# A change to a kernel

A Trainium2 kernel in raw Bass. Each change is traced through the code before it is run; then its result is given, and at the end why.

## The inputs

From the reference program:

~~~python
kernel_name = 'mk_gnn_preln_d4_gnn_r64_d5b215'
~~~

The reference program's inputs, by name, type and shape:

~~~text
x: float32 [100000, 64]
src: int32 [50000]
dst: int32 [50000]
edge_attr_32: float32 [50000, 32]
edge_weight: float32 [50000]
L0_gnn_ln_gamma: float32 [64]
L0_gnn_ln_beta: float32 [64]
L0_gnn_cheb_w: float32 [3, 64, 64]
L0_gnn_cheb_b: float32 [64]
L0_gnn_gat_w: float32 [64, 256]
L0_gnn_att_src: float32 [4, 64]
L0_gnn_att_dst: float32 [4, 64]
L0_gnn_gat_b: float32 [64]
L1_gnn_W1n: float32 [64, 128]
L1_gnn_b1n: float32 [128]
L1_gnn_W2n: float32 [128, 64]
L1_gnn_b2n: float32 [64]
L1_gnn_W1e: float32 [32, 64]
L1_gnn_b1e: float32 [64]
L1_gnn_W2e: float32 [64, 64]
L1_gnn_b2e: float32 [64]
L1_gnn_res_w: float32 [1]
L1_gnn_dp_scale: float32 [1]
L1_gnn_gamma: float32 [64]
L1_gnn_beta: float32 [64]
L2_gnn_W: float32 [64, 64]
L2_gnn_b: float32 [64]
L3_gnn_W: float32 [64, 128]
L3_gnn_b: float32 [64]
L3_gnn_gamma: float32 [64]
L3_gnn_beta: float32 [64]
~~~

## The kernel

This version passes the check below. Parts that the changes do not touch are left out, as marked.

~~~python
from contextlib import ExitStack
import concourse.bass as bass
from concourse import mybir
ALU = mybir.AluOpType
ACT = mybir.ActivationFunctionType
F32 = mybir.dt.float32
I32 = mybir.dt.int32
BF16 = mybir.dt.bfloat16
F16 = mybir.dt.float16
U8 = mybir.dt.uint8
AX_X = mybir.AxisListType.X
P = 128
C = 64
S = 8
G_ROWS = P * S
HALF = G_ROWS // 2
EDGES, NODES = 50000, 100000
GROUPS = -(-EDGES // G_ROWS)
EP = GROUPS * G_ROWS
NODE_GROUPS = -(-NODES // G_ROWS)
NP_ = NODE_GROUPS * G_ROWS
# ... lines 22 to 30 stand in the diff
PARTS = 3
CHUNK = EP // P
ALPHAS = 2 * HEADS + 1
EXCHANGES = (HEADS, HEADS, HEADS, HEADS + 1, HEADS)
BN_STEPS = 10
ODD_EVEN = (16 * ((GROUPS + 1) // 2), 16 * (GROUPS // 2))
RING = 4
HOT_RING = 16
FIRST_TILES = 96
def of_slot(r, n):
    return (n - r + RING - 1) // RING
def take_turns(stages):
    due = [(0, k, gen) for k, gen in enumerate(stages)]
    while due:
        due.sort(key=lambda x: x[:2])
        t, k, gen = due.pop(0)
        nxt = next(gen, None)
        if nxt is not None:
            assert nxt >= t, (nxt, t)
            due.append((nxt, k, gen))
def ring_loop(eng, n, *lags, lead=0, ring=RING):
    k_max = max(len(lags) + 1, lead)
    assert n > k_max + ring
    def step(group_of):
        started = []
        for k, stages in enumerate(lags):
            at = group_of(k)
            if at is not None:
                started += [s for s in (f(*at) for f in stages) if s is not None]
        take_turns(started)
    def fixed(s):
        def at(k):
            g = s - k
            return (g // ring, g % ring, g) if 0 <= g < n else None
        step(at)
    for s in range(k_max):
        fixed(s)
    turns = (n - k_max) // ring
    with eng.Fori(0, turns) as i:
        for q in range(ring):
            def at(k):
                off = k_max + q - k
                return i + off // ring, off % ring, i * ring + off
            step(at)
    for s in range(k_max + ring * turns, n + len(lags) - 1):
        fixed(s)
def hold(eng, sem, value):
    if not (isinstance(value, int) and value < 1):
        eng.wait_ge(sem, value)
        eng.sem_inc(HELD[0], 1)
def after(eng, sem, value):
    if not (isinstance(value, int) and value < 1):
        eng.wait_ge(sem, value)
def of_group(x, g):
    return x[:, bass.ds(g, 1)].rearrange("p a s -> p (a s)")
def half_turns(i, r):
    return i * 2 + r // 2
HELD = [None]
class Norm:
    def __init__(self, sem, t, name, per=1, small=None):
        self.per = per
        self.step, self.centred, self.squared, self.varied, self.rooted = (
            sem(f"{name}_{n}") for n in ("dve_step", "centred", "squared", "variance", "rooted"))
        self.xc, self.sq = t(name + "_xc", [P, S, C])[:], t(name + "_sq", [P, S, C])[:]
        self.sum, self.var, self.sd, self.rstd = (t(f"{name}_{n}", [P, S])[:] for n in ("sum", "var", "sd", "rstd"))
        if small is not None:
            self.sum, self.rstd = small[:, 0:S], small[:, S:2 * S]
    def dve(self, nc, dve, g, k, x, t=0):
        n = g * self.per + k
        yield t
        nc.vector.reduce_sum(self.sum, x, AX_X).then_inc(self.step, 1)
        yield t + 2
        dve.wait_ge(self.step, n * 3 + 1)
        nc.vector.scalar_tensor_tensor(out=self.xc, in0=spread(self.sum), scalar=-1.0 / C, in1=x, op0=ALU.mult,
                                       op1=ALU.add).then_inc(self.centred, 1)
        yield t + 4
        dve.wait_ge(self.squared, n + 1)
        nc.vector.reduce_sum(self.var, self.sq, AX_X).then_inc(self.step, 1)
        yield t + 5
        dve.wait_ge(self.step, n * 3 + 2)
        nc.vector.tensor_scalar(self.var, self.var, 1.0 / C, EPS, ALU.mult, ALU.add).then_inc(self.varied, 1)
        yield t + 7
        dve.wait_ge(self.rooted, n + 1)
# ... lines 114 to 116 left out
    def act(self, nc, act, g, k, t=0):
# ... lines 118 to 123 left out
        nc.scalar.activation(self.sd, self.var, ACT.Sqrt).then_inc(self.rooted, 1)
class NormScaled:
    def __init__(self, sem, t, name):
        self.step, self.centred, self.squared, self.varied, self.rooted, self.scaled = (
            sem(f"{name}_{n}") for n in ("dve_step", "centred", "squared", "variance", "rooted", "scaled"))
        self.xc, self.sq = t(name + "_xc", [P, 2, S, C])[:], t(name + "_sq", [P, S, C])[:]
        self.sum, self.var, self.sd, self.rstd = (t(f"{name}_{n}", [P, S])[:] for n in ("sum", "var", "sd", "rstd"))
    def dve(self, nc, dve, g, r, x, t=0):
# ... lines 132 to 145 left out
        dve.wait_ge(self.rooted, g + 1)
        nc.vector.reciprocal(self.rstd, self.sd).then_inc(self.step, 1)
    def act(self, nc, act, g, r, out, func, freed, t=0):
# ... lines 149 to 153 left out
        nc.scalar.activation(self.sd, self.var, ACT.Sqrt).then_inc(self.rooted, 1)
# ... lines 155 to 160 left out
class NormTwice:
    def __init__(self, sem, t, name, small=None):
        self.summed, self.step, self.centred, self.relu, self.squared, self.varied, self.rooted = (
            sem(f"{name}_{n}") for n in ("summed", "dve_step", "centred", "relu", "squared", "variance", "rooted"))
# ... lines 165 to 180 left out
    def scale(self, nc, dve, g, ticks=(5, 7, 8, 9, 11, 12)):
# ... lines 182 to 198 left out
        dve.wait_ge(self.rooted, g + 1)
# ... lines 200 to 210 left out
    def root(self, nc, act, g, tick=10):
        yield tick
        act.wait_ge(self.varied, g + 1)
        nc.scalar.activation(self.sd, self.var, ACT.Sqrt).then_inc(self.rooted, 1)
# ... lines 215 to 223 left out
def transpose_pairs(nc, out, rows, W):
    flat = rows.rearrange("p s c -> p (s c)")
    for n in range(S // 2):
        last = nc.tensor.transpose(out[:, P * n:P * n + P], flat[:, P * n:P * n + P], W.ident[:])
    return last
def transpose_back(nc, out, columns, W):
    for n in range(S):
        last = nc.tensor.transpose(out[:, C * n:C * n + C], columns[:, slot_cols(n)], W.ident[0:C, 0:C])
# ... lines 232 to 234 left out
        last = nc.tensor.matmul(out[:, HALF * h:HALF * h + HALF], weights[:, h], paired, start=True, stop=True)
# ... lines 236 to 241 left out
def sum_transposed(nc, out, parts, W, n):
    k = parts[0].shape[0]
    for q in range(n):
        at = slice(P * q, P * q + P) if n < S else slot_cols(q)
        for j in (0, 1):
            last = nc.tensor.matmul(out[:, k * q:k * q + k], parts[j][:, at], W.ident[0:k, 0:k],
# ... lines 248 to 251 left out
def spread(v, c=C):
    return v.unsqueeze(2).to_broadcast([P, S, c])
def along(v):
    return v.unsqueeze(1).to_broadcast([P, S, C])
class Bufs:
    pass
def build(nc, A, out):
    ctx = ExitStack()
    with ctx:
# ... lines 261 to 268 left out
        bank = lambda n, k=1: ps[:, 512 * n:512 * (n + k)]
        D = Bufs()
        D.xd, D.hs = (dram("d_" + name, (EP, C)) for name in ("xd", "hs"))
        D.sums1 = dram("d_sums1", (EP, C + 1))
        D.h, D.x1 = (dram("d_" + name, (EP + NP_, C)) for name in ("h", "x1"))
        D.x23 = dram("d_x23", (2 * EP + NP_, C))
        D.hd, D.x1d, D.x2d, D.x3d = D.h[0:EP], D.x1[0:EP], D.x23[0:EP], D.x23[EP + NP_:2 * EP + NP_]
        D.h_lone, D.x1_lone, D.x2_lone = (a[EP:EP + NP_] for a in (D.h, D.x1, D.x23))
        D.ext = dram("d_ext", (NP_, C + 2))
        D.dinv, D.pos = dram("d_dinv", (NP_, 1)), dram("d_pos", (NP_, 1), I32)
        D.ls, D.ls2 = (dram("d_" + name, (GROUPS, P, S), I32) for name in ("ls", "ls2"))
        D.same = dram("d_same", (1, EP), U8)
        D.final_idx = dram("d_final_idx", (GROUPS, P, S), I32)
        D.et = dram("d_et", (C, EP))
        D.pd = dram("d_pd", (C, EP))
        D.hh = dram("d_hh", (C, EP))
        D.att_s = dram("d_att_s", (HEADS, EP))
        D.att_d = dram("d_att_d", (2 * HEADS, EP))
        D.alpha = dram("d_alpha", (ALPHAS, EP))
        grp = lambda a: a.rearrange("(g p s) c -> g p s c", p=P, s=S)
        cols = lambda a: a.rearrange("f (g e) -> g f e", e=G_ROWS)
        W = Bufs()
        W.ident = sb("ident", [P, P])
        W.w02 = sb("w02", [P, P])
        W.w1 = sb("w1", [C, C])
        W.w2x2 = sb("w2x2", [C, C])
        W.gmean = sb("gmean", [P, P])
        W.gatw = sb("gatw", [P, 2, C])
        W.att = sb("att", [C, 2, HEADS])
        W.att_half = sb("att_half", [P, 2, HEADS])
        W.w1n = sb("w1n", [P, 2, P])
        W.w2n = sb("w2n", [P, C])
        W.w1e = sb("w1e", [2 * EDIM, P])
        W.w2e = sb("w2e", [P, P])
        W.l2w = sb("l2w", [P, 2, C])
        W.l3b = sb("l3b", [P, 2, C])
        W.l3ab = sb("l3ab", [P, 2, C])
        W.vecs = sb("vecs", [P, 16])
        VEC = ("cheb_b", "gat_b", "b1n", "b1e", "ln_gamma", "ln_beta", "b2n", "b2e", "dp", "res", "l2b",
               "l3b", "bn_gamma", "bn_beta")
        W.slanted = sb("slanted", [P, 2, 4])
# ... lines 310 to 312 left out
        W.rows = sb("rowvecs", [P, 4, C])
        W.idsE = sb("idsE", [P, 2 * GROUPS, S], I32)
        srcE, dstE = W.idsE[:, 0:GROUPS], W.idsE[:, GROUPS:2 * GROUPS]
        W.countE = sb("countE", [P, GROUPS, S])
        lastE = sb("lastE", [P, GROUPS, S])
        W.finE = sb("finE", [P, GROUPS, S], I32)
        W.posE = sb("posE", [P, GROUPS, S], I32)
        ewE = sb("ewE", [P, GROUPS, S])
        wE = sb("wE", [P, GROUPS, S])
        W.wdE = sb("wdE", [P, GROUPS, S])
        W.loneE = sb("loneE", [P, GROUPS, S], I32)
# ... lines 324 to 333 left out
        W.col, W.ewE, W.wE, W.same, W.lastE = col, ewE, wE, same, lastE
        W.cm, W.w02c, W.cm0, W.cm1, W.gamma1 = (sb(n, [P, P]) for n in ("cm", "w02c", "cm0", "cm1", "gamma1"))
        W.b2e_dp = sb("b2e_dp", [P, 1])
        W.base_b, W.base_slanted = sb("base_b", [P, 1]), sb("base_slanted", [P, 2])
        W.cm0b, W.w1cb, W.w2cb = (sb(n, [C + 1, C]) for n in ("cm0b", "w1cb", "w2cb"))
        W.ones_row, W.beta_rows = sb("ones_row", [1, P]), sb("beta_rows", [1, 2, P // C * 4, C])
        phase(degrees, W, D, bank, srcE, dstE, ewE)
        phase(fold_norms, W, D, bank)
        phase(lone_nodes, W, D, bank)
        phase(first_propagation, W, D, bank)
        phase(second_propagation, W, D, bank)
        with ExitStack() as kept:
            def sm(name, shape):
                return kept.enter_context(nc.sbuf_tensor("sm_" + name, shape, F32))
            M = Bufs()
            M.prev, M.nxt, M.last, M.fm, M.rm, M.gate, M.ones = (
                sm(n, [P, CHUNK]) for n in ("prev", "next", "last", "fm", "rm", "gate", "ones"))
            M.ad = sm("ad", [P, 2 * HEADS, CHUNK])
            M.back, M.own = (sm(n, [P, HEADS, CHUNK]) for n in ("back", "own"))
            phase(attention_sources, W, D, bank, M)
            phase(attention_weights, W, D, bank, M)
        phase(attention_sums, W, D, bank)
        phase(gated_messages, W, D, bank)
        phase(relu_messages, W, D, bank, out)
        stats = sb("bn_stats", [C, 2 * GROUPS * 6])
        phase(edge_convolution, W, D, bank, stats)
        phase(finish_rows, W, D, bank, out, stats)
def load_weights(sp, A, W, parts, loaded):
    col = W.col
    gw2, chw, attb, l3a = parts
    n = [0]
    def ld(o, i):
        n[0] += 16
        sp.dma_start(o, i).then_inc(loaded, 16)
    for h in (0, 1):
        lanes = slice(C * h, C * h + C)
        ld(gw2[lanes], A["L0_gnn_gat_w"].rearrange("k (h f) -> k h f", h=HEADS))
        ld(chw[lanes], A["L0_gnn_cheb_w"].rearrange("k i o -> i k o"))
        ld(W.w1n[lanes, h, :], A["L1_gnn_W1n"])
        ld(W.l2w[lanes, h, :], A["L2_gnn_W"])
        ld(W.l3b[lanes, h, :], A["l3_wt"][C:2 * C, :])
        ld(l3a[lanes], A["l3_wt"][0:C, :])
        for name, key in (("ln_gamma", "L0_gnn_ln_gamma"), ("ln_beta", "L0_gnn_ln_beta"),
                          ("cheb_b", "L0_gnn_cheb_b"), ("gat_b", "L0_gnn_gat_b"),
                          ("b2n", "L1_gnn_b2n"), ("b1e", "L1_gnn_b1e"), ("b2e", "L1_gnn_b2e"),
                          ("l2b", "L2_gnn_b"), ("l3b", "L3_gnn_b"),
                          ("bn_gamma", "L3_gnn_gamma"), ("bn_beta", "L3_gnn_beta")):
            ld(col[name][lanes], A[key].rearrange("(c a) -> c a", a=1))
    ld(col["b1n"], A["L1_gnn_b1n"].rearrange("(c a) -> c a", a=1))
    ld(col["dp"], A["L1_gnn_dp_scale"].rearrange("(c a) -> c a", a=1).to_broadcast([P, 1]))
    ld(col["res"], A["L1_gnn_res_w"].rearrange("(c a) -> c a", a=1).to_broadcast([P, 1]))
    ld(W.w1[:], A["L0_gnn_cheb_w"][1])
    ld(W.w2x2[:], A["L0_gnn_cheb_w"][2])
    for q in (0, 1):
        ld(W.gatw[C * q:C * q + C], A["L0_gnn_gat_w"].rearrange("k (a b f) -> b k a f", a=2, b=2)[q])
    for q, key in enumerate(("L0_gnn_att_src", "L0_gnn_att_dst")):
        ld(attb[:, q], A[key].unsqueeze(0).to_broadcast([C, HEADS, C]))
    ld(W.w2n[:], A["L1_gnn_W2n"])
    for h in (0, 1):
        ld(W.w1e[EDIM * h:EDIM * h + EDIM, C * h:C * h + C], A["L1_gnn_W1e"])
        ld(W.w2e[C * h:C * h + C, C * h:C * h + C], A["L1_gnn_W2e"])
    for q, key in enumerate(("L0_gnn_ln_gamma", "L0_gnn_ln_beta", "L1_gnn_gamma", "L1_gnn_beta")):
        ld(W.rows[:, q], A[key].unsqueeze(0).to_broadcast([P, C]))
    return n[0]
def degrees(nc, A, sem, W, D, bank, srcE, dstE, ewE):
    ctx = ExitStack()
    with ctx:
        t = lambda n, sh, dt=F32: ctx.enter_context(nc.sbuf_tensor(n, sh, dt))
        gw2 = t("gw2", [P, HEADS, C])
        chw = t("chw", [P, 3, C])
        attb = t("attb", [C, 2, HEADS, C])
        prod = t("attprod", [C, 2, HEADS, C])
        l3a = t("l3a", [P, C])
        dnE = t("dnE", [P, GROUPS, S], I32)
        idx0 = t("finidx", [P, GROUPS, S])
        line = t("dst_by_line", [P, 2, CHUNK], I32)
        alike = t("alike", [P, CHUNK], U8)
        hiS, loS, rem = (t(n, [P, GROUPS, S]) for n in ("hiS", "loS", "rem"))
        tmpI = t("tmpI", [P, GROUPS, S], I32)
        part = t("part", [P, GROUPS, S])
        vals = t("vals", [P, GROUPS, S, PARTS], BF16)
        iota_i = t("iota_i", [P, LO], I32)
        iota_hi = t("iota_hi", [P, P], BF16)
        iota_lo = t("iota_lo", [P, LO], F16)
# ... lines 418 to 434 stand in the diff
        with nc.Block() as block:
            @block.sync
            def _(sp):
                sp.dma_start(srcE, A["src_part"]).then_inc(src_in, 16)
                sp.dma_start(ewE[:], A["ew_part"]).then_inc(src_in, 16)
                sp.dma_start(dstE, A["dst_part"]).then_inc(dst_in, 16)
                sp.dma_start(dnE[:], A["next_part"]).then_inc(dst_in, 16)
                for q in (0, 1):
                    sp.dma_start(line[:, q], A["dst_line"][:, q:q + EP].rearrange("a (p n) -> p (a n)", p=P)
                                 ).then_inc(line_in, 16)
                sp.wait_ge(filled, 1)
                sp.dma_start(D.pos.rearrange("(p e) a -> p (e a)", p=P), nowhere[:]).then_inc(places_set, 16)
                sp.wait_ge(cleared, 1)
                loads.append(load_weights(sp, A, W, (gw2, chw, attb, l3a), weights_in))
                sp.wait_ge(alike_done, 1)
                sp.dma_start(D.same.rearrange("a (p n) -> p (a n)", p=P), alike[:]).then_inc(line_st, 16)
                sp.wait_ge(fin_done, 1)
# ... lines 452 to 459 stand in the diff
            @block.gpsimd
            def _(pool):
                nc.gpsimd.iota(iota_i[:], pattern=[[1, LO]], base=0, channel_multiplier=0)
                nc.gpsimd.memset(zero[:], 0.0).then_inc(iotas, 1)
                nc.gpsimd.memset(nowhere[:], int(NOWHERE)).then_inc(filled, 1)
                nc.gpsimd.iota(W.posE[:], pattern=[[G_ROWS, GROUPS], [1, S]], base=0, channel_multiplier=S
                               ).then_inc(pos_ready, 1)
                for x in (W.w02, W.w1e, W.w2e, W.gmean, W.w1n, W.l2w, W.l3b, W.l3ab, W.att_half, W.vecs):
                    last = nc.gpsimd.memset(x[:], 0.0)
                last.then_inc(cleared, 1)
                nc.gpsimd.memset(W.ident[:], 0.0).then_inc(cleared, 1)
                pool.wait_ge(cleared, 2)
                nc.gpsimd.affine_select(out=W.ident[:], in_=W.ident[:], compare_op=ALU.not_equal, fill=1.0,
                                        base=0, pattern=[[-1, P]], channel_multiplier=1).then_inc(cleared, 1)
                pool.wait_ge(places_set, 16)
                def scatter(i, r, g):
                    hold(pool, placed, g + 1)
                    hold(pool, products, (g - 3) * S + HOT_RING)
                    for q in range(S):
                        nc.gpsimd.indirect_dma_start(
                            out=D.pos, out_offset=bass.IndirectOffsetOnAxis(ap=near[:, r, q:q + 1], axis=0),
                            in_=at[:, r, q:q + 1], in_offset=None, bounds_check=NP_ - 1, oob_is_err=False
                        ).then_inc(landed[r], 16)
                ring_loop(pool, GROUPS, [scatter], lead=4)
                for r in range(RING):
                    pool.wait_ge(landed[r], 128 * of_slot(r, GROUPS))
            @block.vector
            def _(dve):
                n = [0]
                def done(ins):
                    n[0] += 1
                    ins.then_inc(dstep, 1)
                def wait():
                    dve.wait_ge(dstep, n[0])
                dve.wait_ge(dst_in, 32)
                done(nc.vector.tensor_tensor(W.lastE[:], dstE, dnE[:], ALU.not_equal))
                wait()
                done(nc.vector.tensor_scalar(idx0[:], W.lastE[:], -NOWHERE, NOWHERE, ALU.mult, ALU.add))
# ... lines 498 to 511 stand in the diff
                    wait()
                    if k < PARTS - 1:
                        done(nc.vector.tensor_copy(part[:], vals[:, :, :, k]))
                        wait()
                        done(nc.vector.tensor_tensor(rem[:], rem[:], part[:], ALU.subtract))
                dve.wait_ge(iotas, 1)
                done(nc.vector.tensor_copy(iota_hi[:], iota_i[:, 0:P]))
                done(nc.vector.tensor_copy(iota_lo[:], iota_i[:]))
                wait()
                hs, ls = (x[:].rearrange("p g s -> p (g s)") for x in (hiS, loS))
                v = vals[:].rearrange("p g s k -> p (g s) k")
                wide = lambda x, k: x.unsqueeze(1).to_broadcast([P, k, P])
                dve.sem_inc(products, HOT_RING)
                def hot(first):
                    def hot(i, r, tile):
                        tile = tile + first
                        dve.wait_ge(products, tile + 1)
                        one = bass.ds(tile, 1)
                        vt = v[:, one, :].rearrange("p a k -> p (a k)")
                        nc.vector.scalar_tensor_tensor(
                            out=hot_w[:, r], in0=wide(iota_hi[:], PARTS), scalar=hs[:, one],
                            in1=vt.unsqueeze(2).to_broadcast([P, PARTS, P]), op0=ALU.is_equal, op1=ALU.mult)
                        nc.vector.tensor_scalar(hot_lo[:, r], iota_lo[:], ls[:, one], None, ALU.is_equal
                                                ).then_inc(hots, 1)
                    return hot
                ring_loop(dve, FIRST_TILES, [hot(0)], ring=HOT_RING)
                dve.wait_ge(line_in, 32)
                nc.vector.tensor_tensor(alike[:], line[:, 0], line[:, 1], ALU.is_equal).then_inc(alike_done, 1)
                nc.vector.memset(W.same[:, EP:EP + 1], 0)
                done(nc.vector.tensor_scalar(W.loneE[:], srcE, EP, None, ALU.add))
                dve.wait_ge(weights_in, loads[0])
                for h in (0, 1):
                    lanes, out_cols = slice(C * h, C * h + C), slice(C * h, C * h + C)
                    done(nc.vector.tensor_tensor(W.w02[lanes, out_cols], chw[lanes, 0], chw[lanes, 2], ALU.subtract))
                    done(nc.vector.tensor_tensor(W.l3ab[lanes, h], l3a[lanes], W.l3b[lanes, h], ALU.subtract))
                    done(nc.vector.reduce_sum(W.gmean[lanes, out_cols], gw2[lanes].rearrange("k h f -> k f h"), AX_X))
                for at_col, slope in ((0, 0.01), (2, 0.1)):
                    for k, f in enumerate((slope, 1.0 - slope)):
                        done(nc.vector.tensor_scalar(W.slanted[:, k, at_col:at_col + 2], W.vecs[:, at_col:at_col + 2], f,
                                                     None, ALU.mult))
                for q in (0, 1):
                    done(nc.vector.tensor_tensor(prod[:, q], gw2[0:C], attb[:, q], ALU.mult))
                wait()
                done(nc.vector.tensor_scalar(W.gmean[:], W.gmean[:], 1.0 / HEADS, None, ALU.mult))
                done(nc.vector.tensor_scalar(W.gatw[:], W.gatw[:], 1.0 / HEADS, None, ALU.mult))
                done(nc.vector.tensor_scalar(W.w2x2[:], W.w2x2[:], 2.0, None, ALU.mult))
                for q in (0, 1):
                    done(nc.vector.reduce_sum(W.att[:, q], prod[:, q], AX_X))
                wait()
                done(nc.vector.tensor_copy(W.att_half[0:C, 0], W.att[:, 0]))
# ... lines 562 to 593 stand in the diff
                act.wait_ge(fin_done, 1)
                def places(i, r, g):
                    after(act, landed[r], i * 128)
                    nc.scalar.activation(near[:, r], of_group(W.finE, g), ACT.Copy)
                    nc.scalar.activation(at[:, r], of_group(W.posE, g), ACT.Copy).then_inc(placed, 1)
                ring_loop(act, GROUPS, [places])
                act.wait_ge(guarded, 1)
                nc.scalar.activation(root[:], deg[:], ACT.Sqrt).then_inc(rooted, 1)
def fold_norms(nc, A, sem, W, D, bank):
    ctx = ExitStack()
    with ctx:
        t = lambda n, sh, dt=F32: ctx.enter_context(nc.sbuf_tensor(n, sh, dt))
        scaled = t("fold_scaled", [P, P])
        turned = t("fold_turned", [C, C + 1])
        step, ready, product, loaded, beta_in, flat, copied, folded = (sem("fold_" + n) for n in (
            "step", "ready", "product", "loaded", "beta_in", "flat", "copied", "folded"))
        with nc.Block() as block:
            @block.sync
            def _(sp):
                for q, name in enumerate(("L0_gnn_ln_beta", "L1_gnn_beta")):
                    sp.dma_start(W.beta_rows[:, q], A[name].unsqueeze(0).unsqueeze(1).to_broadcast([1, S, C])
                                 ).then_inc(loaded, 16)
                sp.dma_start(W.cm0b[C:C + 1], A["L0_gnn_ln_beta"].unsqueeze(0)).then_inc(beta_in, 16)
                sp.wait_ge(loaded, 32)
            @block.vector
            def _(dve):
                nc.vector.memset(W.ones_row[:], 1.0)
                nc.vector.memset(W.cm[:], 0.0).then_inc(step, 1)
                dve.wait_ge(step, 1)
                nc.vector.memset(W.cm[0:C, 0:C], -1.0 / C)
                nc.vector.memset(W.cm[C:P, C:P], -1.0 / C).then_inc(step, 1)
                nc.vector.tensor_scalar(scaled[:], W.w02[:], W.col["ln_gamma"], None, ALU.mult).then_inc(step, 1)
                dve.wait_ge(step, 3)
                nc.vector.tensor_tensor(W.cm[:], W.cm[:], W.ident[:], ALU.add).then_inc(step, 1)
                dve.wait_ge(step, 4)
                for q, out, mat in ((0, W.cm0, W.cm), (2, W.cm1, W.cm), (2, W.gamma1, W.ident)):
                    nc.vector.tensor_tensor(out[:].rearrange("p (h c) -> p h c", h=2),
                                            mat[:].rearrange("p (h c) -> p h c", h=2),
                                            W.rows[:, q].unsqueeze(1).to_broadcast([P, 2, C]), ALU.mult)
                nc.vector.tensor_tensor(W.b2e_dp[:], W.col["b2e"], W.col["dp"], ALU.mult)
                dve.sem_inc(ready, 1)
                nc.vector.tensor_tensor(W.cm0b[0:C], W.cm[0:C, 0:C], W.rows[0:C, 0], ALU.mult).then_inc(flat, 1)
                dve.wait_ge(product, 1)
                nc.vector.tensor_copy(W.w02c[:], bank(0)[:, 0:P])
                nc.vector.tensor_tensor(W.base_b[:], bank(1)[:, 0:1], W.col["cheb_b"], ALU.add).then_inc(step, 1)
                dve.wait_ge(product, 2)
                nc.vector.tensor_copy(turned[:], bank(2)[0:C, 0:C + 1]).then_inc(copied, 1)
                dve.wait_ge(folded, 1)
                nc.vector.tensor_copy(W.w1cb[:], bank(3)[0:C + 1, 0:C])
                nc.vector.tensor_copy(W.w2cb[:], bank(3)[0:C + 1, C:2 * C]).then_inc(copied, 1)
                dve.wait_ge(step, 5)
                for k, f in enumerate((0.01, 0.99)):
                    nc.vector.tensor_scalar(W.base_slanted[:, k:k + 1], W.base_b[:], f, None, ALU.mult)
            @block.tensor
            def _(pe):
                pe.wait_ge(ready, 1)
                nc.tensor.matmul(bank(0)[:, 0:P], W.cm[:], scaled[:], start=True, stop=True)
                nc.tensor.matmul(bank(1)[:, 0:1], W.w02[:], W.col["ln_beta"], start=True, stop=True).then_inc(product, 1)
                pe.wait_ge(beta_in, 16)
                pe.wait_ge(flat, 1)
                nc.tensor.transpose(bank(2)[0:C, 0:C + 1], W.cm0b[:], W.ident[0:C + 1, 0:C + 1]).then_inc(product, 1)
                pe.wait_ge(copied, 1)
                nc.tensor.matmul(bank(3)[0:C + 1, 0:C], turned[:], W.w1[:], start=True, stop=True)
                nc.tensor.matmul(bank(3)[0:C + 1, C:2 * C], turned[:], W.w2x2[:], start=True, stop=True).then_inc(folded, 1)
def rows_by(nc, out, paired, weights, beta, W):
    nc.tensor.matmul(out, W.ones_row[:], beta.rearrange("a s c -> a (s c)"), start=True, stop=False)
    for q in range(S // 2):
        last = nc.tensor.matmul(out[:, P * q:P * q + P], paired[:, P * q:P * q + P], weights[:], start=False,
                                stop=q == S // 2 - 1)
    return last
def lone_nodes(nc, A, sem, W, D, bank):
    ctx = ExitStack()
    with ctx:
        t = lambda n, sh, dt=F32: ctx.enter_context(nc.sbuf_tensor("ln_" + n, sh, dt))
        col = W.col
        x, x1, x2, hb = (t(n, [P, RING, S, C]) for n in ("x", "x1", "x2", "hb"))
        ext = t("ext", [P, RING, S, C + 2])
        dinv, pos = t("dinv", [P, RING, S]), t("pos", [P, RING, S], I32)
        ya, yb = (t(n, [P, S, C]) for n in ("ya", "yb"))
        yaf, ybf = (t(n, [P, HALF]) for n in ("yaf", "ybf"))
# ... lines 674 to 685 left out
        with nc.Block() as block:
            @block.gpsimd
            def _(pool):
                def gather(i, r, g):
                    k, e = r // 2, half_turns(i, r)
                    if r % 2 == 0:
                        hold(pool, m["near_done"], e + 1)
                        hold(pool, xd_st[k], i * 16 + 16)
                        gather_rows(nc, pool, A["x"], near[:, k], xd[:, k], got_x[k], NP_ - 1)
                    else:
                        hold(pool, m["taken"], e - 1)
                        gather_rows(nc, pool, D.dinv, near[:, k], dd[:, k].unsqueeze(2), got_d[k], NP_ - 1)
                ring_loop(pool, NODE_GROUPS, [gather])
            @block.sync
            def _(sp):
# ... lines 701 to 706 left out
                def load(i, r, g):
# ... lines 708 to 710 left out
                    sp.dma_start(dinv[:, r], by_group(D.dinv)[g]).then_inc(tab_in[r], 16)
# ... lines 712 to 783 left out
            def _(pe):
# ... lines 785 to 793 left out
                def mean(i, r, g):
# ... lines 795 to 799 left out
                    for q in range(S // 2):
                        at = slice(P * q, P * q + P)
                        last = nc.tensor.transpose(bank(6)[:, at], hf[:, at], W.ident[:])
# ... lines 803 to 818 left out
            def _(act):
                act.sem_inc(m["tabbed"], RING)
                def a(i, r, g):
                    yield from norm_a.square(nc, act, g, (2, 2))
                    yield from norm_a.root(nc, act, g, 12)
                def tabs(i, r, g):
# ... lines 825 to 829 left out
                    nc.scalar.activation(ext[:, r, :, C], dinv[:, r], ACT.Copy)
# ... lines 831 to 850 left out
                def residual(i, r, g):
                    yield from norm_b.root(nc, act, g, 7)
# ... lines 853 to 862 left out
def first_propagation(nc, A, sem, W, D, bank):
    ctx = ExitStack()
    with ctx:
# ... lines 866 to 868 left out
        turned = bank(0, 2).rearrange("p (h n) -> p h n", h=2)[:, :, 0:S // 2 * (C + 1)]
# ... lines 870 to 876 left out
        names = ("msg_done", "yd_done", "msg_t", "yd_t", "yf_done", "pd_mm", "back", "evacuated", "carry", "weighed",
                 "placed", "beyond", "placed2")
# ... lines 879 to 881 left out
        with nc.Block() as block:
# ... lines 883 to 911 left out
            def _(dve):
# ... lines 913 to 922 left out
                def messages(i, r, g):
# ... lines 924 to 928 left out
                    nc.vector.tensor_tensor(ls[:, r], got[:, r, :, C + 1].bitcast(I32), of_group(W.loneE, g), ALU.min
                                            ).then_inc(m["placed"], 1)
                    yield 6
                    dve.wait_ge(m["placed"], g + 1)
                    nc.vector.tensor_scalar(beyond[:], ls[:, r], EP, EP + NP_, ALU.is_lt, ALU.mult).then_inc(m["beyond"], 1)
# ... lines 934 to 949 left out
            def _(pe):
                def b(i, r, g):
# ... lines 952 to 954 left out
                    for n in range(S):
                        last = nc.tensor.transpose(bank(4, 2)[0:C + 1, slot_cols(n)], msg[:, n], W.ident[:])
# ... lines 957 to 961 left out
                def c(i, r, g):
# ... lines 963 to 973 left out
                    for n in range(S):
                        at = (C + 1) * (n % (S // 2))
                        last = nc.tensor.transpose(turned[:, n // (S // 2), at:at + C + 1], sums[:, r % 2, slot_cols(n)],
                                                   W.ident[0:C + 1, 0:C + 1])
# ... lines 978 to 980 left out
            def _(act):
                def a(i, r, g):
                    yield from norm.square(nc, act, g)
                    yield from norm.root(nc, act, g)
# ... lines 985 to 988 left out
                def c(i, r, g):
# ... lines 990 to 996 left out
                    nc.scalar.activation(g1[:, r].rearrange("p (h s) c -> p h (s c)", h=2), turned, ACT.Copy
# ... lines 998 to 1003 left out
def second_propagation(nc, A, sem, W, D, bank):
    ctx = ExitStack()
    with ctx:
# ... lines 1007 to 1018 left out
        with nc.Block() as block:
# ... lines 1020 to 1082 left out
            def _(pe):
                def b(i, r, g):
# ... lines 1085 to 1087 left out
                    for n in range(S):
                        last = nc.tensor.transpose(bank(4, 2)[0:C + 1, slot_cols(n)], msg[:, r % 2, n], W.ident[:])
# ... lines 1090 to 1125 left out
def attention_sources(nc, A, sem, W, D, bank, M):
    ctx = ExitStack()
    with ctx:
# ... lines 1129 to 1136 left out
        ids, zero = t("sm_ids", [P, 3, CHUNK], I32), t("sm_zero", [P, CHUNK])
# ... lines 1138 to 1143 left out
        with nc.Block() as block:
# ... lines 1145 to 1196 left out
            def _(dve):
                n = [0]
                def done(ins):
                    n[0] += 1
                    ins.then_inc(mask_step, 1)
                def wait():
                    dve.wait_ge(mask_step, n[0])
# ... lines 1204 to 1208 left out
                done(nc.vector.memset(zero[:], 0.0))
                done(nc.vector.memset(M.ones[:], 1.0))
                wait()
                done(nc.vector.tensor_tensor_scan(M.fm[:], M.prev[:], zero[:], 1.0, ALU.mult, ALU.add))
                done(nc.vector.tensor_tensor_scan(rev(M.rm[:]), rev(M.nxt[:]), zero[:], 1.0, ALU.mult, ALU.add))
# ... lines 1214 to 1216 left out
                done(nc.vector.tensor_tensor(M.back[:], M.ad[:, HEADS:], M.last[:].unsqueeze(1).to_broadcast([P, HEADS, CHUNK]),
# ... lines 1218 to 1256 left out
def attention_weights(nc, A, sem, W, D, bank, M):
    ctx = ExitStack()
    with ctx:
# ... lines 1260 to 1263 left out
        prev, nxt, last, fm, rm, gate, ones, ad, back, own = (
            M.prev, M.nxt, M.last, M.fm, M.rm, M.gate, M.ones, M.ad, M.back, M.own)
# ... lines 1266 to 1272 left out
        with nc.Block() as block:
# ... lines 1274 to 1283 left out
            def _(pe):
                for n, k in enumerate(EXCHANGES):
                    pe.wait_ge(m["ex_ready"], 2 * n + 1)
                    for q in (0, 1):
                        last = nc.tensor.transpose(bank(q)[0:k, 0:P], ends[:, q, 0:k], W.ident[:])
                    last.then_inc(m["ends_t"], 1)
                    pe.wait_ge(m["ex_ready"], 2 * n + 2)
                    nc.tensor.transpose(bank(2)[:, 0:k], rows[0:k, 1, 1:P + 1], W.ident[0:k, 0:k]).then_inc(m["carry_t"], 1)
# ... lines 1292 to 1297 left out
            def _(dve):
                n, x = [0], [0]
                def done(ins):
                    n[0] += 1
                    ins.then_inc(m["step"], 1)
                def wait():
                    dve.wait_ge(m["step"], n[0])
# ... lines 1305 to 1328 left out
                def spread_back(k, values):
                    done(nc.vector.tensor_tensor(back[:, 0:k], values, last[:].unsqueeze(1).to_broadcast([P, k, CHUNK]), MUL))
# ... lines 1331 to 1386 left out
                done(nc.vector.tensor_tensor(as_[:], as_[:], last[:].unsqueeze(1).to_broadcast([P, HEADS, CHUNK]), MUL))
# ... lines 1388 to 1390 left out
def attention_sums(nc, A, sem, W, D, bank):
    ctx = ExitStack()
    with ctx:
# ... lines 1394 to 1408 left out
        with nc.Block() as block:
# ... lines 1410 to 1430 left out
            def _(pool):
                def own_rows(i, r, g):
# ... lines 1433 to 1435 left out
                    rows = hd[:, r % 2, 0:S // 2].unsqueeze(2).to_broadcast([P, S // 2, HEADS, C])
                    by = al[:, r % 2, 0:S // 2, HEADS:2 * HEADS].unsqueeze(3).to_broadcast([P, S // 2, HEADS, C])
# ... lines 1438 to 1440 left out
            def _(dve):
# ... lines 1442 to 1446 left out
                def a(i, r, g):
# ... lines 1448 to 1451 left out
                    by = hs[:, r % 2].unsqueeze(2).to_broadcast([P, S, HEADS, C])
                    wt = al[:, r % 2, :, 0:HEADS].unsqueeze(3).to_broadcast([P, S, HEADS, C])
# ... lines 1454 to 1481 left out
            def _(pe):
                def a(i, r, g):
# ... lines 1484 to 1486 left out
                    for n in range(S):
                        last = nc.tensor.transpose(bank(0)[:, ALPHAS * n:ALPHAS * (n + 1)],
                                                   alpha[:, r % 2, slot_cols(n)], W.ident[0:ALPHAS, 0:ALPHAS])
                    last.then_inc(m["al_t"], 1)
                def b(i, r, g):
# ... lines 1492 to 1494 left out
                    for h in (0, 1):
                        for j in range(S // 2):
                            for q in (0, 1):
                                last = nc.tensor.transpose(bank((2, 6)[h] + q)[:, P * j:P * j + P],
                                                           wide[:, r % 2, 2 * j + h, 2 * q:2 * q + 2].rearrange("p h c -> p (h c)"),
                                                           W.ident[:])
# ... lines 1501 to 1690 left out
def relu_messages(nc, A, sem, W, D, bank, out):
    ctx = ExitStack()
    with ctx:
# ... lines 1694 to 1708 left out
        with nc.Block() as block:
# ... lines 1710 to 1728 left out
            def _(pool):
                def gather(i, r, g):
                    hold(pool, inn[r], i * 16 + 16)
                    gather_rows(nc, pool, D.x23[0:EP + NP_], near[:, r], got[:, r], landed[r])
# ... lines 1733 to 1893 left out
def finish_rows(nc, A, sem, W, D, bank, out, stats):
    ctx = ExitStack()
    with ctx:
# ... lines 1897 to 1908 left out
        names = ("tail", "bn_step", "root", "z_done", "msg_done", "carry", "avg_done", "back", "res_done", "freed")
# ... lines 1910 to 1912 left out
        with nc.Block() as block:
# ... lines 1914 to 1926 left out
            def _(pool):
                pool.sem_inc(m["freed"], RING)
                def scatter(i, r, g):
                    hold(pool, ids_in[r], i * 16 + 16)
                    hold(pool, m["res_done"], g + 3)
                    for q in range(S):
                        nc.gpsimd.indirect_dma_start(
                            out=out, out_offset=bass.IndirectOffsetOnAxis(ap=near[:, r, q:q + 1], axis=0),
                            in_=res[:, r, q], in_offset=None, bounds_check=NP_ - 1, oob_is_err=False
# ... lines 1936 to 1941 left out
            def _(dve):
                n = [0]
                def done(ins):
                    n[0] += 1
                    ins.then_inc(m["bn_step"], 1)
                def wait():
                    dve.wait_ge(m["bn_step"], n[0])
# ... lines 1949 to 1958 left out
                dve.wait_ge(m["root"], 1)
# ... lines 1960 to 2002 left out
            def _(act):
                act.wait_ge(m["bn_step"], 5)
                nc.scalar.activation(sc[:, 1:2], sc[:, 0:1], ACT.Sqrt).then_inc(m["root"], 1)
# ... lines 2006 to 2014 left out
def lay_out(inputs):
# ... lines 2016 to 2031 left out
    a["x"] = np.concatenate([x, np.zeros((NP_ - NODES, C), x.dtype)])
    a["l3_wt"] = np.ascontiguousarray(a.pop("L3_gnn_W").T)
    return a
def kernel(**inputs):
# ... lines 2036 to 2041 left out
    out = nc.dram_tensor("out_0", (NP_, C), F32, kind="ExternalOutput").ap()
# ... lines 2043 to 2045 left out
~~~

## The check

Each version is built for the chip and then run in the instruction-level simulator with its race detector on. The run must end, and the outputs must be finite and agree with the reference within bounds. A version can fail by a data race, a semaphore race, a deadlock, NaN or inf, wrong values, a read of memory that it has not written, or a refusal by the build. The simulator fills memory that was never written with NaN and refuses most reads of bytes that still belong to an earlier tile.

## Change 1, to the kernel above

~~~diff
--- before.py
+++ after.py
@@ -22,9 +22,9 @@
 TILES = GROUPS * S
 HEADS = 4
 EDIM = 32
-LO_BITS = 10
-LO = 1 << LO_BITS
-HI = NP_ // LO
+HI_BITS = 7
+LO = NP_ >> HI_BITS
+TURNED = 7
 NOWHERE = 1.0e6
 FAR = 1.0e30
 EPS = 1e-5
@@ -418,17 +418,16 @@
         hot_w = t("hot_w", [P, HOT_RING, PARTS, P], BF16)
         hot_lo = t("hot_lo", [P, HOT_RING, LO], BF16)
         zero = t("zero_bf", [P, P], BF16)
-        deg = t("deg", [P, LO])
-        msk = t("degmask", [P, LO])
-        tab = t("tab", [P, LO])
-        root = t("root", [P, LO])
+        deg, msk, tab, root = (t(n, [P, 2, LO // 2]) for n in ("deg", "degmask", "tab", "root"))
+        histogram = bank(0, 2).rearrange("p (h n) -> p h n", h=2)[:, :, 0:LO // 2]
+        turned = t("tab_turned", [LO // TURNED, TURNED, P])
         nowhere = t("nowhere", [P, NP_ // P], I32)
         near, at = (t(n, [P, RING, S], I32) for n in ("near", "place"))
         (src_in, dst_in, line_in, weights_in, iotas, filled, pos_ready, cleared, dstep, fin_done, alike_done, guarded, hots,
-         products, rooted, tab_done, table_st, places_set, placed, line_st, same_in, fin_st) = map(sem, (
+         products, rooted, tab_done, tab_turned, tab_copied, table_st, places_set, placed, line_st, same_in, fin_st) = map(sem, (
             "src_loaded", "dst_loaded", "line_loaded", "weights_loaded", "iotas", "nowhere_filled", "positions",
             "weights_cleared", "degree_step", "final_ids", "alike_done", "degree_guarded", "onehots_built",
-            "products_done", "degree_rooted", "table_done", "table_stored", "places_set", "places_copied", "line_stored",
+            "products_done", "degree_rooted", "table_done", "table_turned", "table_copied", "table_stored", "places_set", "places_copied", "line_stored",
             "same_loaded", "final_ids_stored"))
         landed = [sem(f"places_written{r}") for r in range(RING)]
         loads = []
@@ -452,8 +451,8 @@
                 sp.dma_start(D.final_idx.rearrange("g p s -> p g s"), W.finE[:]).then_inc(fin_st, 16)
                 sp.wait_ge(line_st, 16)
                 sp.dma_start(W.same[:, 0:EP], D.same.to_broadcast([C + 1, EP])).then_inc(same_in, 16)
-                sp.wait_ge(tab_done, 1)
-                sp.dma_start(D.dinv.rearrange("(h l) c -> h (l c)", l=LO), tab[0:HI]).then_inc(table_st, 16)
+                sp.wait_ge(tab_copied, 1)
+                sp.dma_start(D.dinv.rearrange("(k l h) c -> l k (h c)", k=TURNED, h=P), turned[:]).then_inc(table_st, 16)
                 sp.wait_ge(fin_st, 16)
                 sp.wait_ge(same_in, 16)
                 sp.wait_ge(table_st, 16)
@@ -498,14 +497,14 @@
                 wait()
                 nc.vector.tensor_tensor(W.finE[:], idx0[:], dstE, ALU.add).then_inc(fin_done, 1)
                 dve.wait_ge(src_in, 32)
-                done(nc.vector.tensor_scalar(tmpI[:], srcE, LO_BITS, None, ALU.logical_shift_right))
+                done(nc.vector.tensor_scalar(tmpI[:], srcE, HI_BITS, None, ALU.logical_shift_right))
                 done(nc.vector.tensor_copy(rem[:], ewE[:]))
                 wait()
+                done(nc.vector.tensor_copy(loS[:], tmpI[:]))
+                wait()
+                done(nc.vector.tensor_scalar(tmpI[:], srcE, P - 1, None, ALU.bitwise_and))
+                wait()
                 done(nc.vector.tensor_copy(hiS[:], tmpI[:]))
-                wait()
-                done(nc.vector.tensor_scalar(tmpI[:], srcE, LO - 1, None, ALU.bitwise_and))
-                wait()
-                done(nc.vector.tensor_copy(loS[:], tmpI[:]))
                 for k in range(PARTS):
                     wait()
                     done(nc.vector.tensor_copy(vals[:, :, :, k], rem[:]))
@@ -562,32 +561,42 @@
                 done(nc.vector.tensor_copy(W.att_half[C:P, 1], W.att[:, 0]))
                 ring_loop(dve, TILES - FIRST_TILES, [hot(FIRST_TILES)], ring=HOT_RING)
                 dve.wait_ge(products, TILES + HOT_RING + 1)
-                done(nc.vector.tensor_scalar(msk[:], bank(0, 2), 0.0, None, ALU.is_gt))
-                done(nc.vector.tensor_scalar(deg[:], bank(0, 2), 0.0, None, ALU.is_le))
-                wait()
-                done(nc.vector.tensor_tensor(tab[:], msk[:], bank(0, 2), ALU.mult))
+                done(nc.vector.tensor_scalar(msk[:], histogram, 0.0, None, ALU.is_gt))
+                done(nc.vector.tensor_scalar(deg[:], histogram, 0.0, None, ALU.is_le))
+                wait()
+                done(nc.vector.tensor_tensor(tab[:], msk[:], histogram, ALU.mult))
                 wait()
                 nc.vector.tensor_tensor(deg[:], deg[:], tab[:], ALU.add).then_inc(guarded, 1)
                 dve.wait_ge(rooted, 1)
                 done(nc.vector.reciprocal(deg[:], root[:]))
                 wait()
                 nc.vector.tensor_tensor(tab[:], deg[:], msk[:], ALU.mult).then_inc(tab_done, 1)
+                dve.wait_ge(tab_turned, 1)
+                nc.vector.tensor_copy(turned[:].rearrange("l k h -> l (k h)"), bank(2, 2)[0:LO // TURNED, 0:TURNED * P]
+                                      ).then_inc(tab_copied, 1)
             @block.tensor
             def _(pe):
                 pe.wait_ge(iotas, 1)
                 for b in range(2):
-                    nc.tensor.matmul(bank(b), zero[0:1, :], zero[0:1, 0:1].to_broadcast([1, 512]), start=True, stop=False)
+                    nc.tensor.matmul(histogram[:, b], zero[0:1, :], zero[0:1, 0:1].to_broadcast([1, LO // 2]), start=True, stop=False)
                 def product(i, r, tile):
                     hold(pe, hots, tile + 1)
                     for k in range(PARTS):
                         for h in (0, 1):
-                            last = nc.tensor.matmul(bank(h), hot_w[:, r, k], hot_lo[:, r, 512 * h:512 * h + 512],
+                            last = nc.tensor.matmul(histogram[:, h], hot_w[:, r, k], hot_lo[:, r, LO // 2 * h:LO // 2 * (h + 1)],
                                                     start=False, stop=False)
                     last.then_inc(products, 1)
                 ring_loop(pe, TILES, [product], ring=HOT_RING)
                 for b in range(2):
-                    last = nc.tensor.matmul(bank(b), zero[0:1, :], zero[0:1, 0:1].to_broadcast([1, 512]), start=False, stop=True)
+                    last = nc.tensor.matmul(histogram[:, b], zero[0:1, :], zero[0:1, 0:1].to_broadcast([1, LO // 2]), start=False, stop=True)
                 last.then_inc(products, 1)
+                hold(pe, cleared, 3)
+                hold(pe, tab_done, 1)
+                for k in range(TURNED):
+                    last = nc.tensor.transpose(bank(2, 2)[0:LO // TURNED, P * k:P * k + P],
+                                               tab[:].rearrange("p h n -> p (h n)")[:, LO // TURNED * k:LO // TURNED * (k + 1)],
+                                               W.ident[:])
+                last.then_inc(tab_turned, 1)
             @block.scalar
             def _(act):
                 act.wait_ge(pos_ready, 1)
~~~

### Trace

1. The hunks in order.
 - Constants: `LO_BITS`, `HI` and the old `LO` go; `HI_BITS = 7`, `LO = NP_ >> HI_BITS`, `TURNED = 7` come.
 - Buffers: `deg, msk, tab, root` become `[P, 2, LO // 2]`; `histogram` is a view of PSUM banks 0 and 1; SBUF `turned` and semaphores `tab_turned`, `tab_copied` are new.
 - Sync: waits `tab_copied` and stores `turned` to `D.dinv` through a new rearrangement.
 - Vector, early: shift and mask swap roles between `loS` and `hiS`.
 - Vector, late: table work goes through `histogram`; a copy from banks 2 and 3 into `turned` follows.
 - Tensor: matmuls target `histogram` halves; two `hold`s and seven transposes into banks 2 and 3 follow.

2. Constants. `GROUPS` is ceil(50000/1024) = 49, `EP` = 50176, `NODE_GROUPS` = 98, `NP_` = 100352. `LO` = 100352/128 = 784 exactly, `LO // 2` = 392, and `LO // TURNED` = 112 with 7·112 = 784. All divisions are exact. No printed remaining line uses `HI` or `LO_BITS`; lines left out cannot be checked for those names.

3. Do the semaphore names line up? The unpacking runs `rooted, tab_done, tab_turned, tab_copied, table_st`, and the strings run "degree_rooted", "table_done", "table_turned", "table_copied", "table_stored". Both insertions sit at the same place, so later names keep their pairing. The SBUF name "tab_turned" is distinct from the semaphore string "table_turned".

4. Space. Per partition `deg` to `root` fall from 4·4096 to 4·3136 bytes, and `hot_lo` from 32768 to 16·784·2 = 25088. `iota_i` and `iota_lo` shrink as well. `turned` adds 7·128·4 = 3584. The total falls.

5. Split of the node id. `tmpI` first holds `srcE >> 7`, copied to `loS` after `wait()`. Another `wait()` stands before `bitwise_and` with 127 rewrites `tmpI`, so the copy has finished reading; a third precedes `tensor_copy(hiS[:], tmpI[:])`. The loop's first `wait()` covers `hiS`. Node 99999 gives lo 781, hi 31; node 100351 gives lo 783, hi 127. Is the comparison exact? `iota_lo` is F16 with values to 783, below 2048, and `iota_hi` is BF16 with values to 127, below 256. `iota_i[:, 0:P]` needs 128 of 784 columns. The one-hot equality holds exactly.

6. One-hot ring. `hot_lo[:, r]` and `iota_lo` are both 784 wide. Vector preloads `products` with 16. Tile 0 waits 1; tile 16 waits 17, which means tile 0 is multiplied before slot 0 is rewritten; tile 391 waits 392, meaning 376 tiles (0 to 375) are finished, and slot 7 last held tile 375. PE waits `hots` at `tile + 1`. The narrower row leaves these counts alone.

7. Histogram in PSUM. `bank(0, 2)` is 1024 fp32 columns, split into h = 2 of 512, then cut to 392. `histogram[:, 0]` is columns 0 to 391 in bank 0 and `histogram[:, 1]` is 512 to 903, in bank 1. Each output is 1568 bytes, within one 2 KiB bank, as the Trainium skill's PSUM page requires. Could a half accumulate on stale data? The opening matmul per bank has `start=True` and covers all 392 columns and 128 partitions with zeros; every later one has `start=False` over the same columns. For h = 1 the moving slice is `hot_lo[:, r, 392:784]`, 392 wide. Columns 392 to 511 of each bank are never written, but `histogram` excludes them from every read.

8. Table on Vector. The wait is `TILES + HOT_RING + 1` = 392 + 16 + 1 = 409; PE supplies 392 + 1 and Vector 16, so it is met only after the closing zero matmul. `msk`, `deg` and `tab` share shape [128, 2, 392] with `histogram`, and the multiply has one PSUM input. `guarded`, then Scalar's Sqrt from `deg` to `root` on equal shapes, then `rooted`, reciprocal, `wait()`, and the final multiply incrementing `tab_done`. An empty node gets deg 1 and mask 0, so no division by zero and a finite 0.

9. Transposes. Who guarantees the operands? `hold(pe, cleared, 3)`: the increments are the last weight memset, the ident memset and the `affine_select`, so 3 arrives only once `W.ident` is complete. `hold(pe, tab_done, 1)` covers `tab`. Pool reaches increment 3 before it waits on anything PE makes, so no cycle arises there. The input slice 112k to 112k+112 is contiguous; k = 3 spans 336 to 448 across the half boundary at 392, which is seamless since `tab` is a dense 784 row. Is a shape mismatched? Input [128, 112], identity [128, 128], output [112, 128]: fp32 throughout, and the contraction is 128 partitions.
 Output columns: k = 0 to 3 fill 0 to 511 of bank 2, k = 4 to 6 fill 0 to 383 of bank 3. None straddles a bank.

10. Do later transposes harm earlier ones in the same bank? A starting write clears the bank's bits but not data, and nothing accumulates there. Collisions: Vector touches banks 2 and 3 only after `dve.wait_ge(tab_turned, 1)`, attached to the seventh transpose. The tensor-engine page states that matmuls complete in program order, so that increment covers all seven.

11. Evacuation. Vector reads [0:112, 0:896], exactly the 7·128 written columns; the destination `l k h -> l (k h)` is [112, 896]. It runs over a bank boundary in contiguous columns; the Trainium skill's advanced details say one instruction may read several banks. The output is fp32 SBUF, and `tab_copied` is on the copy itself.

12. Store mapping. The matmul with `hot_w` as stationary puts hi on partitions, so `tab[h, l']` belongs to node 128·l' + h. Then `turned[l, k, h]` = `tab[h, 112k + l]`, node 14336k + 128l + h. The DRAM view "(k l h) c -> l k (h c)" with k = 7, h = 128 infers l = 112 and addresses 14336k + 128l + h. Test: node 99999 has l' = 781 = 112·6 + 109 and h = 31; 86016 + 13952 + 31 = 99999. The map agrees over all 100352 elements. On the SBUF side dim 0 alone steps partitions. The runs are 512 bytes, 7 per partition.

13. Is the store ordered? Sync waits `tab_copied` ≥ 1, whose single increment is the copy, then `table_st` at 16 before the block ends. The removed sync wait on `tab_done` is replaced by a later link of the same chain: `tab_done` to PE, `tab_turned` to Vector, `tab_copied` to sync. PE's wait for `tab_done` stands after its last `products` increment, so Vector is not starved. Each new semaphore has one incrementer and one waiter.

14. Weighing. No fault appears in indices, banks, waits or legality. The riskiest new access is PE's read of `tab` and `W.ident` with the reordered store; `hold(pe, tab_done, 1)`, `hold(pe, cleared, 3)` and the rearrangement in step 12 close it. The residue is unseen lines that might use a removed name. The forecast is that the version passes.

Verdict before the run: it passes the check (chance of passing: 92 in 100).

### Result

The version passed the check. It also gave the right result on a Trainium2 chip.

## Why change 1 passed

A near version failed with a data race:

~~~text
RaceCondition: Single-core race (core 0)
READ(ident) without proper synchronization with prior op WRITE(ident) which is Pool instruction #21, but this READ is only synchronized with Pool instructions through #20.
Prior Instruction I-142 :  PL TensorScalarAffineSelect out=[dt.float32@ident_set:[[128, 128], [1, 128]]] in=[R[Pool_val_1065353216_143], dt.float32@ident_set:[[128, 128], [1, 128]]] base=0 pattern=[[-1, 128]] channel_multiplier=1 compare_op=AluOpType.not_equal fill_value=nan  update:S[weights_cleared]++1
[cut]
~~~

From that version to this one:

~~~diff
--- before.py
+++ after.py
@@ -591,4 +591,5 @@
                     last = nc.tensor.matmul(histogram[:, b], zero[0:1, :], zero[0:1, 0:1].to_broadcast([1, LO // 2]), start=False, stop=True)
                 last.then_inc(products, 1)
+                hold(pe, cleared, 3)
                 hold(pe, tab_done, 1)
                 for k in range(TURNED):
~~~

The change makes the tensor engine read `W.ident` in this block for the first time. The seven transposes take it as identity, and Pool writes it, last of all with the `affine_select` that carries the third increment of `cleared`. `hold(pe, cleared, 3)` keeps this right. The increments are one on the last weight memset, one on `memset(W.ident[:], 0.0)` and one on the `affine_select`, so 3 can only mean that the identity is finished.

The near version differs only by lacking that line. PE's other waits are `iotas`, set by the memset of `zero`, then `hots` and `tab_done`, which Vector sets. The message names READ(ident) against Pool instruction #21, a `TensorScalarAffineSelect` that increments `weights_cleared`, and says the read is ordered only through #20. So the chain through `tab_done`, however late it comes, does not prove that write complete. The reading instruction is cut from the message; it is likely one of the transposes.

The deciding rule comes from the code and the message: a reader on another engine needs a wait or an all-engine barrier that proves its operand's last write complete. The GPSIMD page agrees that completion gates what waits on the instruction's semaphore. Whether the near version gives wrong values on a chip is not run.

The trace in hindsight. The forecast was right. Step 9 decided it: it counted the three increments of `cleared` and tied 3 to the `affine_select`, the very write named in the near version's message. Step 14 named the same access as the riskiest. Recounted: 392 + 16 + 1 = 409 for the `products` wait; 7·112 = 784; node 99999 maps to 86016 + 13952 + 31. Step 2 left open whether left-out lines use `HI` or `LO_BITS`, and the successful build and run settle that. The passing run also settles, for the check, the store mapping of step 12 and the bank-crossing read of step 11; the correct chip run supports both there.

To carry over. When a change gives an engine its first read of a shared constant such as an identity, count the increments up to that constant's last write and check that the reader waits for that count. A wait on the other operand's semaphore need not cover it.
